# A change to a kernel

A Trainium2 kernel in Tile for eight cores. Each change is traced through the code before it is run; then its result is given, and at the end why.

## The inputs

From the reference program:

~~~python
kernel_name = 'mk_recurrent_d1_jaxref_r8_ba447c'
~~~

The reference program's inputs, by name, type and shape, before any split over the cores:

~~~text
L0_attn_x: bfloat16 [4, 1024, 128]
L0_attn_w_qkv: bfloat16 [128, 384]
L0_attn_b_qkv: bfloat16 [384]
L0_attn_w_out: bfloat16 [128, 128]
L0_attn_b_out: bfloat16 [128]
L0_ffn_gate_w: bfloat16 [16, 128]
L0_ffn_gate_bias: bfloat16 [16]
L0_ffn_Wg: bfloat16 [16, 64, 128]
L0_ffn_Wu: bfloat16 [16, 64, 128]
L0_ffn_Wd: bfloat16 [16, 128, 64]
L0_ffn_Ws_g: bfloat16 [128, 128]
L0_ffn_Ws_u: bfloat16 [128, 128]
L0_ffn_Ws_d: bfloat16 [128, 128]
~~~

## The kernel

This version passes the check below.

~~~python
from concourse import mybir, bass
BF = mybir.dt.bfloat16
F = mybir.dt.float32
I32 = mybir.dt.int32
AF = mybir.ActivationFunctionType
OP = mybir.AluOpType
AX = mybir.AxisListType
E = mybir.EngineType
NEG = -1.0e30
SCALE = 8 ** -0.5
BOUND = 60.0
def input_shard_spec():
    return {"L0_attn_x": (("core_a", "core_b"), None, None)}
def kernel(tc, ins, outs):
    nc = tc.nc
    with (
        tc.sbuf_pool(name="sb", bufs=1) as sb,
        tc.sbuf_pool(name="wk", bufs=3) as wk,
        tc.psum_pool(name="ps", bufs=1) as ps,
    ):
        with tc.manual_schedule():
            build(tc, nc, ins, outs[0], sb, wk, ps)
def build(tc, nc, ins, out, sb, wk, ps):
    V, S, G, T = nc.vector, nc.scalar, nc.gpsimd, nc.tensor
    def U(name, dt=F):
        return ps.tile([128, 2, 512 if dt is F else 1024], dt, name=name, tag="u", bufs=2)
    def P1(name, shape=(128, 512), dt=F):
        return ps.tile(list(shape), dt, name=name, tag="s", bufs=3)
    def mm(o, l, r, st, sp=True):
        return T.matmul(o, lhsT=l, rhs=r, start=st, stop=sp, skip_group_check=True)
    x = ins["L0_attn_x"]
    xs = sb.tile([128, 8, 128], BF, name="xs")
    xv = x[0].rearrange("(s p) d -> p s d", p=128)
    nc.sync.dma_start(out=xs[:, 0:2, :], in_=xv[:, 0:2, :])
    nc.scalar.dma_start(out=xs[:, 2:5, :], in_=xv[:, 2:5, :])
    nc.sync.dma_start(out=xs[:, 5:8, :], in_=xv[:, 5:8, :])
    S.preload_act_table_set("natural_log_exp_and_others")
    wqkv = sb.tile([128, 384], BF, name="wqkv")
    nc.scalar.dma_start(out=wqkv[:], in_=ins["L0_attn_w_qkv"][:, :])
    brow = sb.tile([1, 384], BF, name="brow")
    nc.sync.dma_start(out=brow[:], in_=ins["L0_attn_b_qkv"].rearrange("(o n) -> o n", o=1))
    gw = sb.tile([16, 128], BF, name="gw")
    nc.scalar.dma_start(out=gw[:], in_=ins["L0_ffn_gate_w"][:, :])
    wd = sb.tile([128, 16, 64], BF, name="wd")
    nc.sync.dma_start(out=wd[:], in_=ins["L0_ffn_Wd"].rearrange("e h i -> h e i"))
    wuN = sb.tile([128, 1, 1024], BF, name="wuN")
    nc.sync.dma_start_transpose(out=wuN[:], in_=ins["L0_ffn_Wu"].rearrange("e i h -> (e i) h"))
    wsT = [sb.tile([128, 1, 128], BF, name=f"wsT{i}") for i in range(3)]
    for i, k in ((1, "L0_ffn_Ws_u"), (0, "L0_ffn_Ws_g"), (2, "L0_ffn_Ws_d")):
        nc.sync.dma_start_transpose(out=wsT[i][:], in_=ins[k][:, :])
    wgN = sb.tile([128, 1, 1024], BF, name="wgN")
    nc.sync.dma_start_transpose(out=wgN[:], in_=ins["L0_ffn_Wg"].rearrange("e i h -> (e i) h"))
    gb = sb.tile([128, 16], BF, name="gb")
    nc.sync.dma_start(out=gb[:], in_=ins["L0_ffn_gate_bias"].rearrange("(o n) -> o n", o=1).to_broadcast([128, 16]))
    wo = sb.tile([128, 128], BF, name="wo")
    nc.sync.dma_start(out=wo[0:96, :], in_=ins["L0_attn_w_out"][32:128, :])
    nc.sync.dma_start(out=wo[96:128, :], in_=ins["L0_attn_w_out"][0:32, :])
    bo = sb.tile([1, 128], BF, name="bo")
    nc.sync.dma_start(out=bo[:], in_=ins["L0_attn_b_out"].rearrange("(o n) -> o n", o=1))
    par_sp = nc.sync.snap(nc.sync.partition_id() % 2)
    xo = sb.tile([128, 2, 256], BF, name="xo")
    for c in range(2):
        for jj in range(2):
            nc.sync.dma_start(out=xo[64 * jj : 64 * jj + 64, c, :].rearrange("t (e d) -> t e d", e=2),
                              in_=x[0, bass.ds(par_sp * 128 + 512 * c + 256 * jj, 128)].rearrange("(t e) d -> t e d", e=2))
    fill = sb.tile([128, 512], BF, name="fill")
    V.memset(fill[:], 0.0)
    ones = sb.tile([1, 128], BF, name="ones")
    V.memset(ones[:], 1.0)
    qG = [sb.tile([128, 512], BF, name=f"qG{a}") for a in range(4)]
    for a in range(4):
        V.memset(qG[a][:], 0.0)
    eps = sb.tile([128, 1], F, name="eps")
    V.memset(eps[:], 1e-5)
    par_v = nc.vector.snap(nc.vector.partition_id() % 2)
    vG = sb.tile([128, 8, 4, 9], BF, name="vG")
    V.memset(vG[:, :, :, 8:9], 1.0)
    vL = sb.tile([128, 8, 4, 25], BF, name="vL")
    V.memset(vL[:, :, :, 24:25], 1.0)
    gs8 = sb.tile([128, 4, 8], F, name="gs8")
    V.memset(gs8[:], NEG)
    idn = sb.tile([128, 128], BF, name="idn")
    G.memset(idn[:], 0.0)
    G.affine_select(out=idn[:], in_=idn[:], compare_op=OP.not_equal, fill=1.0, base=0, pattern=[[-1, 128]], channel_multiplier=1)
    xnT = sb.tile([128, 9 * 128], BF, name="xnT")
    G.memset(xnT[:, 0:128], 0.0)
    prow = sb.tile([1, 2, 4, 32], BF, name="prow")
    G.memset(prow[:], 0.0)
    c2 = sb.tile([1, 2], BF, name="c2")
    G.memset(c2[:, 0:1], NEG)
    G.memset(c2[:, 1:2], 0.0)
    for t, row in ((1, 27), (0, 9)):
        V.tensor_copy(prow[:, t, :, row : row + 1], c2[:, bass.ds(par_v, 1)].unsqueeze(1).to_broadcast([1, 4, 1]))
    wqk = sb.tile([128, 4, 4, 32], BF, name="wqk")
    G.memset(wqk[:], 0.0)
    bqk = sb.tile([1, 4, 4, 32], BF, name="bqk")
    G.memset(bqk[:], 0.0)
    G.memset(bqk[:, 0, :, 9:10], 1.0)
    G.memset(bqk[:, 1, :, 8:9], 1.0)
    G.memset(bqk[:, 2, :, 27:28], 1.0)
    G.memset(bqk[:, 3, :, 24:27], 1.0)
    wq, wk_, wv_ = wqkv[:, 0:128], wqkv[:, 128:256], wqkv[:, 256:384]
    bq, bk, bv = brow[:, 0:128], brow[:, 128:256], brow[:, 256:384]
    rm4 = sb.tile([128, 3, 4], F, name="rm4")
    G.memset(rm4[:], 1.0)
    G.affine_select(out=rm4[:], in_=rm4[:], compare_op=OP.is_ge, fill=0.0, base=0, pattern=[[-8, 3], [-32, 4]], channel_multiplier=1)
    G.affine_select(out=rm4[:], in_=rm4[:], compare_op=OP.is_ge, fill=0.0, base=7, pattern=[[8, 3], [32, 4]], channel_multiplier=-1)
    G.affine_select(out=rm4[:], in_=rm4[:], compare_op=OP.not_equal, fill=1.0, base=-24, pattern=[[-1, 3], [-32, 4]], channel_multiplier=1)
    G.affine_select(out=rm4[:], in_=rm4[:], compare_op=OP.not_equal, fill=1.0, base=-27, pattern=[[0, 3], [-32, 4]], channel_multiplier=1)
    rmask = sb.tile([128, 3], F, name="rmask")
    for i, src in ((1, wk_), (0, wq)):
        G.tensor_copy(wqk[:, 2 + i, :, 0:24], src[:, 32:128].rearrange("p (a d) -> p a d", a=4))
        G.tensor_copy(wqk[:, i, :, 0:8], src[:, 0:32].rearrange("p (a d) -> p a d", a=4))
    for i, src in ((0, bq), (1, bk)):
        G.tensor_copy(bqk[:, i, :, 0:8], src[:, 0:32].rearrange("p (a d) -> p a d", a=4))
        G.tensor_copy(bqk[:, 2 + i, :, 0:24], src[:, 32:128].rearrange("p (a d) -> p a d", a=4))
    w4 = wqk[:].rearrange("p t a c -> p t (a c)")
    b4 = bqk[:].rearrange("p t a c -> p t (a c)")
    pr = prow[:].rearrange("p t a c -> p t (a c)")
    maskL = sb.tile([128, 32], BF, name="maskL")
    G.memset(maskL[:], 0.0)
    for h in range(2):
        sl = maskL[64 * h : 64 * h + 64, :]
        G.affine_select(out=sl, in_=sl, compare_op=OP.is_ge, fill=NEG, base=0, pattern=[[-1, 32]], channel_multiplier=1)
        G.affine_select(out=sl, in_=sl, compare_op=OP.is_ge, fill=NEG, base=32, pattern=[[1, 32]], channel_multiplier=-1)
    maskM = sb.tile([128, 32], BF, name="maskM")
    G.tensor_scalar(maskM[:], maskL[:], 0.0, 3.0e38, OP.is_ge, OP.mult)
    hblk = sb.tile([128, 16], F, name="hblk")
    G.memset(hblk[:], 1.0)
    G.affine_select(out=hblk[:], in_=hblk[:], compare_op=OP.is_ge, fill=0.0, base=0, pattern=[[-8, 16]], channel_multiplier=1)
    G.affine_select(out=hblk[:], in_=hblk[:], compare_op=OP.is_ge, fill=0.0, base=7, pattern=[[8, 16]], channel_multiplier=-1)
    maskD = sb.tile([128, 128], BF, name="maskD")
    G.memset(maskD[:], 0.0)
    G.affine_select(out=maskD[:], in_=maskD[:], compare_op=OP.is_ge, fill=NEG, base=0, pattern=[[1, 128]], channel_multiplier=-1)
    r3 = sb.tile([96, 3], F, name="r3")
    G.memset(r3[:], 1.0)
    G.affine_select(out=r3[:], in_=r3[:], compare_op=OP.is_ge, fill=0.0, base=0, pattern=[[-32, 3]], channel_multiplier=1)
    G.affine_select(out=r3[:], in_=r3[:], compare_op=OP.is_ge, fill=0.0, base=31, pattern=[[32, 3]], channel_multiplier=-1)
    i3 = sb.tile([96, 32], BF, name="i3")
    G.tensor_tensor(i3[:], idn[0:96, 0:32], idn[0:96, 32:64], OP.add)
    G.tensor_tensor(i3[:], i3[:], idn[0:96, 64:96], OP.add)
    pg = ps.tile([128, 512], F, name="pg", tag="w", bufs=1)
    mm(pg[:], fill[:, 0:128], fill[:], True, False)
    def warm(n, cols=368):
        for i in range(n):
            mm(pg[:, 144 : 144 + cols], fill[:, 0:128], fill[:, 0:cols], False)
    warm(75, 70)
    bst = sb.tile([128, 8, 6], F, name="bst")
    mv = sb.tile([128, 8, 2], F, name="mv")
    lnv = sb.tile([128, 8], F, name="lnv")
    rstd = sb.tile([128, 8], F, name="rstd")
    nmr = sb.tile([128, 8], F, name="nmr")
    xn = sb.tile([128, 8, 128], BF, name="xn")
    tp = [P1(f"tp{h}", (128, 544), BF) for h in range(2)]
    wdT = sb.tile([128, 8, 128], BF, name="wdT")
    wdv = wd[:].rearrange("h e i -> h (e i)").rearrange("h (p r) -> h r p", r=8)
    wgv = wgN[:, 0, :].rearrange("d (p r) -> d r p", r=8)
    wuv = wuN[:, 0, :].rearrange("d (p r) -> d r p", r=8)
    def wgT(r):
        return wgv[:, r, :] if r < 8 else wsT[0][:, 0, :]
    def wuT(r):
        return wuv[:, r, :] if r < 8 else wsT[1][:, 0, :]
    def wdTr(r):
        return wdT[:, r, :] if r < 8 else wsT[2][:, 0, :]
    gwT = sb.tile([128, 16], BF, name="gwT")
    bcol = sb.tile([128, 8], F, name="bcol")
    bab = sb.tile([128, 2], F, name="bab")
    bvc = sb.tile([128, 1], BF, name="bvc")
    def rs(h):
        r = slice(4 * h, 4 * h + 4)
        S.activation(lnv[:, r], mv[:, r, 1], AF.Ln, bias=eps[:, 0:1])
        S.activation(rstd[:, r], lnv[:, r], AF.Exp, scale=-0.5)
    def nrm_s(lo, hi):
        V.scalar_tensor_tensor(nmr[:, lo:hi], mv[:, lo:hi, 0], -1.0, rstd[:, lo:hi], OP.mult, OP.mult)
        for s in range(lo, hi):
            S.activation(xn[:, s, :], xs[:, s, :], AF.Identity, bias=nmr[:, s : s + 1], scale=rstd[:, s : s + 1])
    def nrm_v(s):
        V.tensor_scalar(xn[:, s, :], xs[:, s, :], mv[:, s, 0:1], rstd[:, s : s + 1], OP.subtract, OP.mult)
    for s in range(4):
        V.bn_stats(bst[:, s, :], xs[:, s, :])
    for s in range(4):
        V.bn_aggr(mv[:, s, :], bst[:, s, :])
    rs(0)
    for s in range(4, 8):
        V.bn_stats(bst[:, s, :], xs[:, s, :])
    for s in range(4, 8):
        V.bn_aggr(mv[:, s, :], bst[:, s, :])
    nrm_s(0, 1)
    rs(1)
    for s in range(1, 4):
        nrm_v(s)
    nrm_s(6, 7)
    T.transpose(tp[1][:, 512:528], gw[:], idn[0:16, 0:16])
    for s in range(4):
        T.transpose(tp[0][:, 128 * s : 128 * s + 128], xn[:, s, :], idn[:])
    nrm_v(4)
    nrm_v(5)
    nrm_v(7)
    V.tensor_copy(xnT[:, bass.ds((1 - par_v) * 128, 512)], tp[0][:, 0:512])
    misc = P1("misc")
    for i, row in enumerate([b4[:, t, :] for t in range(4)] + [bq, bk]):
        mm(misc[:, i : i + 1], row, ones[:, 0:1], i == 0)
    mm(misc[0:96, 6:7], bv[:, 32:128], ones[:, 0:1], False)
    mm(misc[96:128, 6:7], bv[:, 0:32], ones[:, 0:1], False)
    wtp = ps.tile([128, 2, 1024], BF, name="wtp", tag="u", bufs=2)
    for r in range(8):
        T.transpose(wtp[:, 0, 128 * r : 128 * r + 128], wdv[:, r, :], idn[:])
    S.copy(wdT[:].rearrange("p r h -> p (r h)"), wtp[:, 0, :])
    for s in range(4, 8):
        T.transpose(tp[1][:, 128 * (s % 4) : 128 * (s % 4) + 128], xn[:, s, :], idn[:])
    warm(1)
    V.tensor_copy(xnT[:, bass.ds((1 - par_v) * 128 + 512, 512)], tp[1][:, 0:512])
    own = xnT[:, 128 : 128 + 1024].rearrange("p (j two t) -> p j two t", j=4, two=2)[:, :, 0, :]
    V.tensor_copy(bcol[:, 0:7], misc[:, 0:7])
    V.tensor_reduce(rmask[:], rm4[:], AX.X, OP.add)
    V.tensor_copy(gwT[:], tp[1][:, 512:528])
    V.scalar_tensor_tensor(bab[:], bcol[:, 4:6], -1.0, bcol[:, 4:6], OP.mult, OP.max)
    V.tensor_copy(bvc[:], bcol[:, 6:7])
    qT = [sb.tile([128, 512], BF, name=f"qT{t}") for t in range(2)]
    kT = [sb.tile([128, 1024], BF, name=f"kT{t}") for t in range(2)]
    qL = sb.tile([128, 3, 512], BF, name="qL")
    bm = sb.tile([128, 4], F, name="bm")
    bmax = sb.tile([1, 1], F, name="bmax")
    flag = sb.tile([1, 1], I32, name="flag")
    lgv = misc[:, 64:128]
    def kproj(t):
        pk = U("pk")
        for hb in range(2):
            mm(pk[:, hb, :], w4[:, 2 * t + 1, :], xnT[:, 512 * hb : 512 * hb + 512], True, hb == 1)
        mm(pk[:, 0, 0:128], pr[:, t, :], ones[:], False)
        S.activation(kT[t][:], pk[:].rearrange("p b n -> p (b n)"), AF.Identity, bias=bcol[:, 2 * t + 1 : 2 * t + 2])
    def qproj(t):
        pq = P1("pq")
        mm(pq[:], w4[:, 2 * t, :], own, True)
        return pq
    e_ = sb.tile([128, 64], F, name="e_")
    sc = sb.tile([128, 64], F, name="sc")
    pc = [P1("pc0")]
    mm(pc[0][:], wk_, xnT[:, 0:512], True)
    pq1 = qproj(1)
    pc.append(U("pc1"))
    mm(pc[1][:, 0, :], wk_, xnT[:, 512:1024], True)
    S.activation(qT[1][:], pq1[:], AF.Identity, bias=bcol[:, 2:3])
    xnO = sb.tile([128, 512], BF, name="xnO")
    G.tensor_copy(xnO[:].rearrange("p (j t) -> p j t", j=4), own)
    for r in range(3):
        G.tensor_scalar(qL[:, r, :], qT[1][:], rmask[:, r : r + 1], 0.0, OP.mult, OP.add)
    V.tensor_reduce(bm[:, 0:1], pc[0][:], AX.X, OP.max, apply_absolute_value=True)
    V.tensor_reduce(bm[:, 3:4], pc[1][:, 0, :], AX.X, OP.max, apply_absolute_value=True)
    pcq = P1("pcq")
    mm(pcq[:], wq, own, True)
    kproj(1)
    for j in range(4):
        mm(lgv[:, 16 * j : 16 * j + 16], own[:, j, :], gwT[:], True)
    V.tensor_reduce(bm[:, 1:2], pcq[:], AX.X, OP.max, apply_absolute_value=True)
    V.scalar_tensor_tensor(bm[:, 0:1], bm[:, 0:1], bm[:, 3:4], bab[:, 1:2], OP.max, OP.add)
    V.scalar_tensor_tensor(bm[:, 2:3], bm[:, 1:2], bab[:, 0:1], bm[:, 0:1], OP.add, OP.mult)
    kproj(0)
    mm(misc[0:1, 130:146], bm[:, 2:3], hblk[:], True)
    pq0 = qproj(0)
    V.tensor_reduce(bmax[:], misc[0:1, 130:146], AX.X, OP.max)
    V.tensor_scalar(flag[:], bmax[:], BOUND / SCALE, None, OP.is_lt)
    V.tensor_scalar(qT[0][:], pq0[:], bcol[:, 0:1], None, OP.add)
    for a in range(4):
        G.tensor_copy(qG[a][32 * a : 32 * a + 32, :], qT[0][32 * a : 32 * a + 32, :])
    pw = {}
    def vproj(g):
        pw[g] = P1(f"pw{g}")
        for i in range(4):
            j, cp = (4 * g + i) // 2, i % 2
            for p2 in range(2):
                st = 128 * (2 * j + 1) + 64 * cp + 32 * p2 - 32
                mm(pw[g][64 * p2 : 64 * p2 + 64, 96 * i : 96 * i + 96], xnT[:, st : st + 64], wv_[:, 32:128], True)
    for s in range(8):
        mm(misc[:, 256 + 32 * s : 288 + 32 * s], xnT[:, 128 * s : 128 * s + 128], wv_[:, 0:32], False)
    vproj(1)
    mm(pw[1][0:1, 384:512], bvc[:], wo[:], True)
    def l_band():
        u = U("ul")
        for b in range(2):
            mm(u[:, b, 0:384], idn[:], maskL[:].unsqueeze(1).to_broadcast([128, 12, 32]), True, False)
        return u
    band0 = l_band()
    safe = nc.values_load(flag[0:1, 0:1], engines=(E.PE, E.DVE, E.Activation, E.Pool), min_val=0, max_val=1)
    with tc.If(safe == 0):
        true_max(tc, nc, sb, U, P1, mm, qT, kT, qL, qG, rmask, maskD, idn)
    sf = sb.tile([128, 4, 4, 4], F, name="sf")
    hi = sb.tile([128, 16, 2], F, name="hi")
    s2 = sb.tile([128, 16, 2], F, name="s2")
    s1 = sb.tile([128, 4, 4], F, name="s1")
    m8 = sb.tile([128, 4, 8], F, name="m8")
    off = sb.tile([128, 4, 4], F, name="off")
    mk = sb.tile([128, 4, 16], F, name="mk")
    m9 = sb.tile([128, 4, 8], F, name="m9")
    sel = sb.tile([128, 4, 16], F, name="sel")
    ws = sb.tile([128, 4], F, name="ws")
    cw = sb.tile([128, 4, 16], BF, name="cw")
    cwx = sb.tile([128, 4, 128], BF, name="cwx")
    cwb = sb.tile([128, 512], BF, name="cwb")
    up = sb.tile([128, 9, 512], BF, name="up")
    bo2 = sb.tile([1, 128], BF, name="bo2")
    sc4 = sc[:].rearrange("p (j e) -> p j e", j=4)
    sfx = sf[:].rearrange("p j g e -> p (j g) e")
    def vcopy(g):
        V.tensor_copy(vL[:, 4 * g : 4 * g + 4, :, 0:24].rearrange("p s a d -> p (s a) d"), pw[g][:, 0:384].rearrange("p (x d) -> p x d", d=24))
    def vgcopy():
        V.tensor_copy(vG[:, :, :, 0:8].rearrange("p s h d -> p (s h) d"), misc[:, 256:512].rearrange("p (x d) -> p x d", d=8))
    def sigm0():
        S.activation(e_[:], lgv, AF.Exp, scale=-1.0)
    def sigm1():
        V.tensor_scalar(e_[:], e_[:], 1.0, None, OP.add)
        V.reciprocal(sc[:], e_[:])
    def route0():
        V.tensor_tensor(sf[:].rearrange("p j g e -> p j (g e)"), sc4, gb[:].unsqueeze(1).to_broadcast([128, 4, 16]), OP.add)
    def route2():
        V.tensor_tensor(hi[:], sfx[:, :, 0:2], sfx[:, :, 2:4], OP.max)
        V.tensor_tensor(s2[:], sfx[:, :, 0:2], sfx[:, :, 2:4], OP.add)
        V.tensor_tensor(s1[:].rearrange("p j g -> p (j g)"), hi[:, :, 0], hi[:, :, 1], OP.add)
        V.tensor_tensor(s2[:, :, 0], s2[:, :, 0], s2[:, :, 1], OP.max)
    def route3():
        V.tensor_tensor(gs8[:, :, 0:4], s1[:], s2[:, :, 0].rearrange("p (j g) -> p j g", j=4), OP.max)
        for j in range(4):
            V.max(m8[:, j, :], gs8[:, j, :])
    def route4():
        V.tensor_tensor(off[:], gs8[:, :, 0:4], m8[:, :, 1:2].to_broadcast([128, 4, 4]), OP.is_lt)
    def route5():
        V.scalar_tensor_tensor(
            mk[:].rearrange("p j (g e) -> p (j g) e", g=4),
            off[:].rearrange("p j g -> p (j g)").unsqueeze(2).to_broadcast([128, 16, 4]),
            NEG, sfx, OP.mult, OP.add)
    def route6():
        for j in range(4):
            V.max(m9[:, j, :], mk[:, j, :])
    def route7():
        V.tensor_tensor(sel[:], mk[:], m9[:, :, 3:4].to_broadcast([128, 4, 16]), OP.is_ge)
    def route8():
        V.tensor_tensor(sel[:], sel[:], sc4, OP.mult)
    def route9():
        V.tensor_reduce(ws[:], sel[:], AX.X, OP.add)
    def route10():
        V.tensor_scalar(ws[:], ws[:], 1e-20, None, OP.add)
        V.reciprocal(ws[:], ws[:])
    def route12():
        V.scalar_tensor_tensor(cw[:], sel[:], 2.5, ws[:].unsqueeze(2).to_broadcast([128, 4, 16]), OP.mult, OP.mult)
        G.tensor_copy(cwx[:].rearrange("p j (e r) -> p (j e) r", r=8), cw[:].rearrange("p j e -> p (j e)").unsqueeze(2).to_broadcast([128, 64, 8]))
    def cwbc():
        pcb = P1("pcb")
        for j in range(4):
            mm(pcb[:, 128 * j : 128 * j + 128], cwx[:, j, :], idn[:], j == 0)
        V.tensor_copy(cwb[:], pcb[:])
    def upm(r):
        pu = P1("pu")
        mm(pu[:], wuT(r), xnO[:], True)
        if r < 8:
            V.tensor_tensor(up[:, 1 + r, :], pu[:], cwb[:], OP.mult)
        else:
            V.tensor_copy(up[:, 0, :], pu[:])
    def outbias():
        V.tensor_tensor(bo2[:], pw[1][0:1, 384:512], bo[:], OP.add)
    ctxT = sb.tile([128, 512], BF, name="ctxT")
    acc = []
    po = []
    def l_scores(jp, ap, u=None):
        st = u is None
        if st:
            u = U("ul")
        for jj in range(2):
            for c in range(4):
                for b in range(2):
                    a = 2 * ap + b
                    q0 = 128 * (2 * jp + jj) + 32 * c
                    k0 = 128 * (2 * (2 * jp + jj) + 1) + 32 * (c - 1)
                    col = 192 * jj + 96 * (c // 2)
                    p0 = 64 * (c % 2)
                    mm(u[p0 : p0 + 64, b, col : col + 96], kT[1][32 * a : 32 * a + 32, k0 : k0 + 64],
                       qL[32 * a : 32 * a + 32, :, q0 : q0 + 32], st)
        return u, 384
    def l_mask(jp, ap, pt):
        v = pt[:, :, 0:384].rearrange("p b (x q) -> p b x q", q=32)
        V.tensor_tensor(v, v, maskM[:].unsqueeze(1).unsqueeze(1).to_broadcast([128, 2, 12, 32]), OP.min)
    def l_out(jp, ap, pt):
        if not acc:
            acc.extend(P1(f"acc{p2}") for p2 in range(2))
        for jj in range(2):
            for b in range(2):
                for c in range(4):
                    a = 2 * ap + b
                    p2, cp = c % 2, c // 2
                    col = 192 * jj + 96 * cp
                    o = 100 * (2 * jj + cp) + 25 * a
                    mm(acc[p2][0:96, o : o + 25], pt[64 * p2 : 64 * p2 + 64, b, col : col + 96],
                       vL[64 * p2 : 64 * p2 + 64, 2 * (2 * jp + jj) + cp, a, :], True)
    cL = [sb.tile([96, 2, 2, 2, 96], BF, name=f"cL{jp}") for jp in range(2)]
    rl = sb.tile([96, 2, 16], F, name="rl")
    rlm = sb.tile([96, 2, 16, 3], F, name="rlm")
    def l_av(p2):
        return acc[p2][0:96, 0:400].rearrange("p (x n) -> p x n", n=25)
    def l_na(jp):
        for p2 in range(2):
            V.reciprocal(rl[:, p2, :], l_av(p2)[:, :, 24])
    def l_nb(jp):
        V.tensor_tensor(rlm[:].rearrange("p b x r -> p (b x) r"), rl[:].rearrange("p b x -> p (b x)").unsqueeze(2).to_broadcast([96, 32, 3]),
                        r3[:].unsqueeze(1).to_broadcast([96, 32, 3]), OP.mult)
    def l_nc(jp):
        for p2 in range(2):
            V.tensor_tensor(cL[jp][:, :, :, p2, :].rearrange("p j c (a r d) -> p (j c) a r d", a=4, r=3),
                            l_av(p2)[:, :, 0:24].rearrange("p (x a) (r d) -> p x a r d", a=4, d=8),
                            rlm[:, p2, :, :].rearrange("p (x a) r -> p x a r", a=4).unsqueeze(4).to_broadcast([96, 4, 4, 3, 8]), OP.mult)
    ptl = {}
    def l_tr(jp):
        ptl[jp] = P1("ptl")
        for x in range(8):
            mm(ptl[jp][0:96, 32 * x : 32 * x + 32], cL[jp][:, x // 4, (x // 2) % 2, x % 2, :], i3[:], True)
    def l_trc(jp):
        V.tensor_copy(ctxT[0:96, 256 * jp : 256 * jp + 256], ptl[jp][0:96, 0:256])
    def g_scores(hp, slots):
        u = U("ug")
        n = 0
        for s in slots:
            w = 512 - 128 * (s // 2)
            for b in range(2):
                mm(u[:, b, n : n + w], kT[0][:, 128 * s : 128 * s + 128], qG[2 * hp + b][:, 512 - w : 512], True)
            n += w
        return u, n
    def g_mask(hp, slots, pt):
        n = 0
        for s in slots:
            if s % 2:
                v = pt[:, :, n : n + 128]
                G.affine_select(out=v, in_=v, compare_op=OP.is_ge, fill=0.0, base=0, pattern=[[0, 2], [1, 128]], channel_multiplier=-1)
            n += 512 - 128 * (s // 2)
    def g_out(hp, slots, pt):
        n = 0
        for s in slots:
            for b in range(2):
                a = 2 * hp + b
                for j in range(s // 2, 4):
                    c = n + 128 * (j - s // 2)
                    mm(pg[:, 36 * j + 9 * a : 36 * j + 9 * a + 9], pt[:, b, c : c + 128], vG[:, s, a, :], False)
            n += 512 - 128 * (s // 2)
    cG = sb.tile([128, 4, 32], BF, name="cG")
    rg = sb.tile([128, 16], F, name="rg")
    def g_norm(j0, j1):
        gv = pg[:, 36 * j0 : 36 * j1].rearrange("p (h n) -> p h n", n=9)
        r = rg[:, 4 * j0 : 4 * j1]
        V.reciprocal(r, gv[:, :, 8])
        V.tensor_tensor(cG[:, j0:j1, :].rearrange("p j (h d) -> p (j h) d", d=8), gv[:, :, 0:8], r.unsqueeze(2).to_broadcast([128, 4 * (j1 - j0), 8]), OP.mult)
    def g_tr(j0, j1):
        ptg = ps.tile([128, 1024], BF, name="ptg", tag="w", bufs=1)
        for j in range(j0, j1):
            T.transpose(ptg[96:128, 128 * j : 128 * j + 128], cG[:, j, :], idn[:], tile_position=(0, 96))
        return lambda: V.tensor_copy(ctxT[96:128, 128 * j0 : 128 * j1], ptg[96:128, 128 * j0 : 128 * j1])
    def pairs(v, c):
        return v[:, 256 * c : 256 * c + 256].rearrange("d (t e) -> d e t", e=2)
    def obias():
        po.append(P1("po", (128, 2, 2, 128)))
        mm(po[0][:], ones[:, 0:128], bo2[:].unsqueeze(1).to_broadcast([1, 4, 128]), True, False)
    def oproj(c):
        for e in range(2):
            mm(po[0][:, c, e, :], pairs(ctxT, c)[:, e, :], wo[:], False)
    L = [("l", 1, 0), ("l", 1, 1), ("l", 0, 0), ("l", 0, 1)]
    GU = [("g", hp, sl) for sl in ((0,), (1,), (2,), (3,), (4, 5), (6, 7)) for hp in range(2)]
    units = [L[0], L[1], GU[0], GU[1], L[2], GU[2], L[3]] + GU[3:]
    side = {
        0: [lambda: vcopy(0)],
        2: [lambda: l_na(1), lambda: l_nb(1), lambda: l_nc(1)],
        3: [cwbc],
        4: [lambda: upm(0)],
        5: [lambda: l_tr(1), lambda: l_trc(1)],
        6: [lambda: upm(1)],
        7: [lambda: l_na(0), lambda: l_nb(0), lambda: l_nc(0), lambda: upm(2)],
        8: [lambda: warm(1)],
        9: [lambda: upm(3), lambda: upm(4)],
        10: [lambda: l_tr(0), lambda: l_trc(0)],
        11: [lambda: upm(5), lambda: upm(8)],
        12: [lambda: upm(6)],
        13: [lambda: upm(7)],
    }
    every = [sb.tile([128, 8, 256], BF, name=f"every{c}") for c in range(2)]
    mine = [sb.tile([128, 256], BF, name=f"mine{c}") for c in range(2)]
    with tc.collective(replica_groups=[list(range(8))], shared_outs=[e[:] for e in every], sems=2) as cc:
        sco = {}
        act = sb.tile([128, 9, 512], BF, name="act")
        halves = [(c, k0, k1) for c in range(2) for k0, k1 in ((0, 2), (2, 4), (4, 6), (6, 8), (8, 9))]
        hg = {}
        py = {}
        gt = sb.tile([128, 2, 256], BF, name="gt")
        vo = sb.tile([128, 2, 256], F, name="vo")
        def hgm(gs):
            u = P1("hx", (128, 1, 512)) if gs == (4,) else U("hg")
            for i, g in enumerate(gs):
                c, k0, k1 = halves[g]
                hg[g] = u[:, i, 0 : 256 * (k1 - k0)]
                for k in range(k0, k1):
                    o = 256 * (k - k0)
                    mm(hg[g][:, o : o + 256], wgT((k + 8) % 9), xnO[:, 256 * c : 256 * c + 256], k == k0)
        def gate(g):
            c, k0, k1 = halves[g]
            w = 256 * (k1 - k0)
            sg = wk.tile([128, 512], BF, name="sg", bufs=6)
            S.activation(sg[:, 0:w], hg[g], AF.Silu)
            V.tensor_tensor(act[:, k0:k1, 256 * c : 256 * c + 256], sg[:, 0:w].rearrange("p (k n) -> p k n", n=256), up[:, k0:k1, 256 * c : 256 * c + 256], OP.mult)
        def residual(c):
            py[c] = P1(f"py{c}", (128, 2, 128))
            for e in range(2):
                mm(py[c][:, e, :], pairs(xnO, c)[:, e, :], idn[:], e == 0, False)
        def down(g):
            c, k0, k1 = halves[g]
            for k in range(k0, k1):
                for e in range(2):
                    mm(py[c][:, e, :], pairs(act[:, k, :], c)[:, e, :], wdTr((k + 8) % 9), False, k == 8)
        def finish_a(c):
            S.activation(gt[:, c, :], py[c][:].rearrange("p e d -> p (e d)"), AF.Silu)
        def finish_b(c):
            V.tensor_tensor(vo[:, c, :], gt[:, c, :], po[0][:, c, :, :].rearrange("p e d -> p (e d)"), OP.mult)
        def finish_c(c):
            V.tensor_tensor(mine[c][:], vo[:, c, :], xo[:, c, :], OP.add)
            cc.remote_dma_broadcast_einops(every[c][:], mine[c][:], remote_sem=cc.sems[c], repeat="R p f -> S p R f")
        ov = out.rearrange("b (h jj p t e) d -> h jj p t b (e d)", h=2, jj=2, p=2, e=2)
        def store(c, engines):
            cc.wait_inc(cc.sems[c], 16, acquire=[every[c][:]])
            ev = every[c][:].rearrange("(jj t) (b p) f -> jj p t b f", jj=2, p=2)
            for jj in range(2):
                for p in range(2):
                    engines[2 * jj + p].dma_start(out=ov[c, jj, p], in_=ev[jj, p])
        def scores(i):
            if i < len(units):
                t = units[i]
                sco[i] = g_scores(*t[1:]) if t[0] == "g" else l_scores(*t[1:], l_band() if i < 2 else None)
            else:
                hgm(((0, 1), (2, 3))[i - len(units)])
        pts = {}
        def outp(i):
            t = units[i]
            (l_out if t[0] == "l" else g_out)(*t[1:], pts[i])
        sigm0()
        sigm1()
        sco[0] = l_scores(*units[0][1:], band0)
        scores(1)
        vcopy(1)
        vproj(0)
        route0()
        outbias()
        route2()
        route3()
        vgcopy()
        route4()
        route5()
        route6()
        route7()
        route8()
        route9()
        route10()
        route12()
        warm(2)
        due = {}
        for i in range(len(units)):
            due.setdefault(i + 1, []).append(i)
        for i in range(len(units)):
            u, n = sco[i]
            t = units[i]
            pt = pts[i] = wk.tile([128, 2, 512], BF, name="pt", bufs=5)
            S.activation(pt[:, :, 0:n], u[:, :, 0:n], AF.Exp, scale=SCALE)
            if t[0] == "g":
                g_mask(*t[1:], pt)
            elif i > 1:
                l_mask(*t[1:], pt)
            scores(i + 2)
            if i in (1, 3):
                warm(1)
            for k in due.get(i, []):
                outp(k)
            for f in side.get(i, []):
                f()
        outp(len(units) - 1)
        hgm((4,))
        residual(0)
        obias()
        g_norm(0, 4)
        tail = []
        pe = {
            0: [],
            1: [lambda: hgm((5, 6)), lambda: tail.append(g_tr(0, 4)), lambda: down(0), lambda: down(1)],
            2: [lambda: tail[0](), lambda: down(2)],
            3: [lambda: hgm((7, 8)), lambda: down(3)],
            4: [lambda: down(4), lambda: oproj(0), lambda: oproj(1)],
            5: [lambda: residual(1), lambda: down(5)],
            6: [lambda: hgm((9,)), lambda: down(6)],
            7: [lambda: finish_a(0), lambda: finish_b(0), lambda: down(7)],
            8: [lambda: finish_c(0), lambda: down(8)],
            9: [lambda: down(9)],
        }
        for g in range(len(halves)):
            gate(g)
            for f in pe[g]:
                f()
        for f in (finish_a, finish_b, finish_c):
            f(1)
        store(0, (nc.sync,) * 4)
        store(1, (nc.gpsimd, nc.sync, nc.sync, nc.sync))
def true_max(tc, nc, sb, U, P1, mm, qT, kT, qL, qG, rmask, maskD, idn):
    V, G, T = nc.vector, nc.gpsimd, nc.tensor
    band = sb.tile([128, 160], BF, name="band")
    G.memset(band[:], 0.0)
    G.affine_select(out=band[:], in_=band[:], compare_op=OP.is_ge, fill=NEG, base=0, pattern=[[1, 160]], channel_multiplier=-1)
    G.affine_select(out=band[:], in_=band[:], compare_op=OP.is_ge, fill=NEG, base=32, pattern=[[-1, 160]], channel_multiplier=1)
    selm = sb.tile([16, 2, 4, 32], BF, name="selm")
    G.memset(selm[:], 0.0)
    G.affine_select(out=selm[:, 0, :, 8:9], in_=selm[:, 0, :, 8:9], compare_op=OP.not_equal, fill=1.0, base=0, pattern=[[-1, 4], [0, 1]], channel_multiplier=1)
    G.affine_select(out=selm[:, 1, :, 24:27], in_=selm[:, 1, :, 24:27], compare_op=OP.not_equal, fill=1.0, base=-4, pattern=[[-3, 4], [-1, 3]], channel_multiplier=1)
    kL = sb.tile([128, 3, 1024], BF, name="kL")
    for r in range(3):
        V.tensor_scalar(kL[:, r, :], kT[1][:], rmask[:, r : r + 1], None, OP.mult)
    fu = [U("fu0")] * 2
    nm = sb.tile([128, 16], F, name="nm")
    nmb = sb.tile([128, 16], BF, name="nmb")
    mT = sb.tile([16, 512], BF, name="mT")
    for j in range(4):
        ns = 2 * j + 2
        for a in range(4):
            u = fu[a % 2]
            uf = u[:].rearrange("p b n -> p (b n)")
            for lo in range(0, ns, 4):
                hi = min(lo + 4, ns)
                mm(uf[:, 128 * lo : 128 * hi], qT[0][32 * a : 32 * a + 32, 128 * j : 128 * j + 128], kT[0][32 * a : 32 * a + 32, 128 * lo : 128 * hi], True, hi != ns)
            mm(uf[:, 128 * ns - 128 : 128 * ns], maskD[:], idn[:], False)
            V.tensor_reduce(nm[:, a : a + 1], uf[:, 0 : 128 * ns], AX.X, OP.max)
        for a in range(4):
            u = fu[a % 2]
            k0 = 128 * (2 * j + 1) - 32
            mm(u[:, 0, 0:480], idn[:], band[:].unsqueeze(1).to_broadcast([128, 3, 160]), True, False)
            mm(u[:, 0, 0:480], qT[1][32 * a : 32 * a + 32, 128 * j : 128 * j + 128], kL[32 * a : 32 * a + 32, :, k0 : k0 + 160], False)
            V.tensor_reduce(nm[:, 4 + 3 * a : 7 + 3 * a], u[:, 0, 0:480].rearrange("p (r n) -> p r n", r=3), AX.X, OP.max)
        V.tensor_scalar(nmb[:], nm[:], -1.0, None, OP.mult)
        mm(fu[0][0:16, 0, 0:128], nmb[:], idn[:], True)
        V.tensor_copy(mT[:, 128 * j : 128 * j + 128], fu[0][0:16, 0, 0:128])
    for t in range(2):
        mm(fu[t][:, 0, :], selm[:, t, :, :].rearrange("p a c -> p (a c)"), mT[:], True)
        V.tensor_tensor(qT[t][:], qT[t][:], fu[t][:, 0, :], OP.add)
    for r in range(3):
        V.tensor_scalar(qL[:, r, :], qT[1][:], rmask[:, r : r + 1], None, OP.mult)
    for a in range(4):
        V.tensor_copy(qG[a][32 * a : 32 * a + 32, :], qT[0][32 * a : 32 * a + 32, :])
~~~

## The check

Each version is built for the chip and then run in the instruction-level simulator with its race detector on. The run must end, and the outputs must be finite and agree with the reference within bounds. A version can fail by a data race, a semaphore race, a deadlock, NaN or inf, wrong values, a read of memory that it has not written, or a refusal by the build. The simulator fills memory that was never written with NaN and refuses most reads of bytes that still belong to an earlier tile. Tile gives a tile its slot at its first write; tiles of one tag take their slots in the order in which the code first writes them, while other ready work may be reordered; a deadlock over slots is found when the kernel is built.

## Change 1, to the kernel above

~~~diff
--- before.py
+++ after.py
@@ -463,18 +463,19 @@
     units = [L[0], L[1], GU[0], GU[1], L[2], GU[2], L[3]] + GU[3:]
     side = {
         0: [lambda: vcopy(0)],
-        2: [lambda: l_na(1), lambda: l_nb(1), lambda: l_nc(1)],
+        2: [lambda: l_na(1), lambda: l_nb(1)],
         3: [cwbc],
-        4: [lambda: upm(0)],
-        5: [lambda: l_tr(1), lambda: l_trc(1)],
-        6: [lambda: upm(1)],
-        7: [lambda: l_na(0), lambda: l_nb(0), lambda: l_nc(0), lambda: upm(2)],
+        4: [lambda: warm(1), lambda: l_nc(1)],
+        5: [lambda: warm(1), lambda: upm(0)],
+        6: [lambda: l_tr(1), lambda: l_trc(1)],
+        7: [lambda: l_na(0), lambda: l_nb(0), lambda: l_nc(0), lambda: upm(1)],
         8: [lambda: warm(1)],
-        9: [lambda: upm(3), lambda: upm(4)],
+        9: [lambda: upm(2), lambda: upm(3)],
         10: [lambda: l_tr(0), lambda: l_trc(0)],
-        11: [lambda: upm(5), lambda: upm(8)],
-        12: [lambda: upm(6)],
-        13: [lambda: upm(7)],
+        11: [lambda: upm(4), lambda: upm(8)],
+        12: [lambda: upm(5)],
+        13: [lambda: upm(6)],
+        14: [lambda: upm(7)],
     }
     every = [sb.tile([128, 8, 256], BF, name=f"every{c}") for c in range(2)]
     mine = [sb.tile([128, 256], BF, name=f"mine{c}") for c in range(2)]
@@ -555,7 +556,7 @@
         warm(2)
         due = {}
         for i in range(len(units)):
-            due.setdefault(i + 1, []).append(i)
+            due.setdefault(i + (2 if i == 4 else 1), []).append(i)
         for i in range(len(units)):
             u, n = sco[i]
             t = units[i]
~~~

### Trace

1. The diff, hunk by hunk.
   - `side[2]` loses `l_nc(1)`. `l_na(1)` and `l_nb(1)` remain (`rl`, `rlm`, reads of `acc`).
   - `side[4]` becomes `warm(1)` and `l_nc(1)` (`pg` columns 144 to 511; `acc`, `rlm`, `cL[1]`).
   - `side[5]` becomes `warm(1)` and `upm(0)` (tag "s", `up[:, 1]`).
   - `side[6]` becomes `l_tr(1)` and `l_trc(1)` (tag "s", `ctxT`).
   - `side[7]` keeps the `l_n*(0)` calls and takes `upm(1)`.
   - `side[9]` to `side[14]` shift the other `upm` calls one place later and add key 14.
   - `due` sends unit 4 to key 6 instead of 5.

2. The unit list is `[L[0], L[1], GU[0], GU[1], L[2], GU[2], L[3]] + GU[3:]`. `GU` has 6 × 2 = 12 entries, so there are 7 + 9 = 16 units, and the loop runs i = 0..15. Is key 14 reached? Yes, because 14 < 16. The `upm` arguments by key are 5:0, 7:1, 9:2 and 3, 11:4 and 8, 12:5, 13:6, 14:7. Each of 0..8 appears once, so all nine planes of `up` are written.

3. The `due` table. Unit 0 goes to key 1, 1 to 2, 2 to 3, 3 to 4, 4 to 6, 5 to 6, 6 to 7, and so on to unit 14 at key 15. Unit 15 is at key 16, which the loop never visits, but `outp(len(units) - 1)` follows the loop. Key 6 holds [4, 5], and key 5 is absent, for which `due.get(i, [])` gives an empty list. No unit is dropped or doubled.

4. Does the shared `acc` lose jp = 1 data before `l_nc(1)` reads it? `if not acc` makes the two tiles once, so units 0 and 1 (jp = 1) and units 4 and 6 (jp = 0) write the same columns `o = 100 * (2 * jj + cp) + 25 * a`. The order at i = 1 is `outp(0)`. At i = 2 it is `outp(1)`, then `l_na(1)` and `l_nb(1)`. At i = 4 it is `outp(3)` (a g unit), then `l_nc(1)`. At i = 6 it is `outp(4)`, the first jp = 0 write. With the old key 5 the read would also have come first. Because the write follows the read in the code, Tile's access history gives the matmul a wait on the vector read. The two also lie on one bank, and that wait covers the collision the Trainium skill's PSUM page describes for a TensorE write beside a VectorE read. Closed by program order plus the tracked dependency.

5. Is `rl` or `rlm` overwritten between `l_nb(1)` and the later `l_nc(1)`? Their only other writers are `l_na(0)` and `l_nb(0)` at key 7, after key 4. `rlm` holds jp = 1 values throughout keys 2 to 4. `l_na(0)` at key 7 runs after `outp(4)` (key 6) and `outp(6)` (key 7, which runs before the side list), so all four head groups (`a` = 0 to 3) of jp = 0 are in `acc` by then.

6. Does `l_tr(1)` read a written `cL[1]`? `l_nc(1)` at key 4 writes `cL[1][:, :, :, p2, :]` for p2 = 0 and 1, which is the whole tile. `l_tr(1)` at key 6 reads it with `x // 4, (x // 2) % 2, x % 2`. `l_trc(1)` then fills `ctxT[0:96, 256:512]`, long before `oproj`.

7. Slots of tag "s" (three). When `acc0` and `acc1` are first written at i = 1, `misc` has had its last read in `vgcopy`, `pw1` its last in `outbias`, and `pw0` its last in `vcopy(0)` at key 0. The two `acc` tiles then stay live until `l_nc(0)` at key 7, which leaves one slot. The tiles first written in that window are `pcb` at key 3, `pu0` at key 5 and `ptl[1]` at key 6. Each has its single reader directly after it: `V.tensor_copy(cwb[:], pcb[:])`, the multiply of `upm(0)`, and the copy in `l_trc(1)`. Could a matmul wait for a slot whose reader is queued behind that matmul's own consumers? At key 5 `pu0` waits for the `cwb` copy, which DVE has queued at key 3. At key 6 `ptl[1]` waits for the DVE multiply queued at key 5. Neither reader depends on the waiting matmul, so no cycle forms.

8. The same tag later. `upm(1)` stands after `l_nc(0)` in `side[7]`, and the old code had one more tile, `pu1`, inside the narrow window. Keys 9 to 14 place `pu2`, `pu3`, `ptl[0]`, `pu4`, `pu8`, `pu5`, `pu6` and `pu7`, each read at once. After the loop come `hx`, `py0` and `po`, three tiles with every earlier one finished. `hx` is freed by `gate(4)`, and `py1` comes at `pe[5]`. The tail fits.

9. Slots of "pt" (five). Unit i's tile reuses a slot after unit i − 5. Unit 4's tile now lives to key 6, and its slot is next needed around i = 9. At i = 6 the live tiles are 4, 5 and 6, so five slots suffice. The Activation queue therefore never waits on a matmul later than itself.

10. Tag "u" (two). `scores(6)` at i = 4 needs the slot of unit 4, whose exponential is issued earlier in that trip. `hgm((0, 1))` is `scores(16)`, at i = 14, before `upm(7)` in the same trip, and it needs unit 14's slot, read by the exponential of that trip. Moving `upm(7)` to key 14 puts it behind those matmuls on TensorE, and its DVE multiply blocks nothing that they need.

11. Does `upm(7)` at key 14 come late for a reader? It writes `up[:, 8, :]`, which `gate(4)` and `gate(9)` read (halves with k0 = 8), both after the loop. `upm(8)` at key 11 writes plane 0 for `gate(0)`. `cwb`, read by `upm(0)` at key 5, is written by `cwbc` at key 3.

12. Do the two added `warm(1)` calls damage `pg`? They run `mm(pg[:, 144 : 144 + cols], ..., False)` with cols = 368, columns 144 to 511, on `fill`, which is all zero. `g_out` uses columns `36 * j + 9 * a`, at most 36·3 + 27 + 9 = 144 exclusive. The operands are disjoint, the flag does not clear bits, and the opening `mm(pg[:], ..., True, False)` had set every column. The new calls at keys 4 and 5 precede `g_norm` and the `ptg` tile, so tag "w" keeps its order.

13. Does putting `outp(4)` beside `outp(5)` disturb `g_out`'s sums? Unit 4 writes `acc` and unit 5 writes `pg`, in different banks. `start=True` in `l_out` clears bits only in the `acc` banks, where nothing accumulates. `l_mask` for unit 4 is queued at i = 4, before its use at key 6.

14. Weighing. No operand, shape or semaphore of the collective changes. The riskiest new access is the delayed `l_nc(1)` read of `acc` against `outp(4)`, closed by `l_nc(1)` standing at key 4 and the `due` entry at key 6. The one-slot window on tag "s" holds one tile fewer than before. The forecast is that the version passes.

Verdict before the run: it passes the check (chance of passing: 95 in 100).

### Result

The version passed the check.

## Why change 1 passed

A near version deadlocked:

~~~text
concourse.bass_interp.DeadlockException: Deadlock detected!
Tile pcb_820 (needed by I-821, InstMatmult from kernel.py::30) is waiting for a slot of tag 's' of pool 'ps' (bufs=3); all of that tag's slots are held by acc0_750, acc1_751, pw0_703.
If the tiles on a line above must be live at the same time, raise bufs= for their tag or give some of them another tag.
Core 0, ins I-822, InstMatmult from kernel.py::30 deadlocked waiting for instruction I-821, InstMatmult from kernel.py::30 to start in instruction I-822
Core 0, ins I-823, InstMatmult from kernel.py::30 deadlocked waiting for instruction I-821, InstMatmult from kernel.py::30 to start in instruction I-823
[cut]
~~~

From that version to this one:

~~~diff
--- before.py
+++ after.py
@@ -463,7 +463,8 @@
     units = [L[0], L[1], GU[0], GU[1], L[2], GU[2], L[3]] + GU[3:]
     side = {
+        0: [lambda: vcopy(0)],
         2: [lambda: l_na(1), lambda: l_nb(1)],
         3: [cwbc],
-        4: [lambda: warm(1), lambda: vcopy(0), lambda: l_nc(1)],
+        4: [lambda: warm(1), lambda: l_nc(1)],
         5: [lambda: warm(1), lambda: upm(0)],
         6: [lambda: l_tr(1), lambda: l_trc(1)],
~~~

Tag "s" has `bufs=3`. From i = 1 `acc0` and `acc1` hold two slots, because `acc` is made once and read until `l_nc(0)` at key 7. Every tile first written meanwhile must use the third slot: `pcb` at key 3, `pu0` at key 5, `ptl` for `l_tr(1)` at key 6. That slot comes from `pw0`, whose last reader is `vcopy(0)`. The kept line `0: [lambda: vcopy(0)]` puts that read ahead of `cwbc`.

The near version lacks that line and has `vcopy(0)` at key 4. Its message says `pcb_820` waits for a slot held by `acc0_750, acc1_751, pw0_703`. The code shows the cycle, and the move of `vcopy(0)` is all that differs between the two versions: the `pcb` matmul needs the slot of `pw0`; `vcopy(0)`, which would free it, stands behind `V.tensor_copy(cwb[:], pcb[:])` on the same in-order Vector queue; that copy needs `pcb`. The holders come from the message, the order from the code.

The delayed `l_nc(1)` is safe too. It reads `acc` at key 4, and `outp(4)`, the first jp = 0 write, stands at key 6 through `2 if i == 4 else 1`. Each later "s" tile in the window is read directly after it is written.

On a chip. No chip run of this version is shown, and a pass in the simulator leaves that open.

The trace in hindsight. The forecast was right. Step 7 decided it: it names `pw0`'s last read as "`vcopy(0)` at key 0" and shows one slot left for `pcb`, `pu0` and `ptl[1]`. The near run bears out that this read must precede `pcb`.

Step 1 is false in "shift the other `upm` calls one place later": `upm(3)` stays at key 9 and `upm(8)` at key 11, while `upm(2)` and `upm(4)` move two keys, from 7 to 9 and from 9 to 11. Step 2's list is right, so nothing rests on the slip.

Step 14 ranks the `acc` read as the riskiest new access and says of the slot window only that it holds one tile fewer; the near run shows that this window deadlocks once `vcopy(0)` comes after `cwbc`. The pass settles the slot doubt at the build and the `acc` order doubt in the simulator.

To carry over. When side work is moved between trips under `tc.manual_schedule` and two long-lived tiles hold two of a tag's three slots, check that the last read of the third slot's tile stays ahead, on its in-order queue, of the reader of the next tile of that tag.
